# A change to a kernel

A Trainium2 kernel in Tile for eight cores. Each change is traced through the code before it is run; then its result is given, and at the end why.

## The inputs

From the reference program:

~~~python
kernel_name = 'mk_vit_tower_cls_d1_tok_img768_r4_4e0fca'
~~~

The reference program's inputs, by name, type and shape, before any split over the cores:

~~~text
x: bfloat16 [64, 224, 224, 3]
cls_tok: bfloat16 [1, 1, 192]
L0_tok_W: bfloat16 [192, 768]
L0_tok_b: bfloat16 [192]
L0_tok_cls_token: bfloat16 [1, 1, 192]
L0_tok_pos_embed: bfloat16 [1, 197, 192]
L0_attn_W_attn: bfloat16 [192, 576]
L0_attn_b_attn: bfloat16 [576]
L0_attn_W_proj: bfloat16 [192, 192]
L0_attn_b_proj: bfloat16 [192]
L0_ffn_phi: bfloat16 [64, 16, 192]
L0_ffn_ln_g: bfloat16 [64, 192]
L0_ffn_ln_b: bfloat16 [64, 192]
L0_ffn_w1: bfloat16 [64, 192, 384]
L0_ffn_b1: bfloat16 [64, 384]
L0_ffn_w2: bfloat16 [64, 384, 192]
L0_ffn_b2: bfloat16 [64, 192]
~~~

## The kernel

This version passes the check below.

~~~python
import numpy as np
from concourse import bass, mybir
FP32 = mybir.dt.float32
BF16 = mybir.dt.bfloat16
I32 = mybir.dt.int32
ACT = mybir.ActivationFunctionType
ALU = mybir.AluOpType
AX = mybir.AxisListType
NB = 8
S = 198
D = 192
H = 12
NE = 64
T = 99
TOK = ((0, T), (T, T))
EPS = 1e-5
SAFE_LO, SAFE_HI = 1e-14, 1e14
FORCE_SLOW = False
LAG = 3
NW = 3
def input_shard_spec():
    return {"x": (("core_a", "core_b", "hbm"), None, None, None)}
def kernel(tc, ins, outs):
    nc = tc.nc
    PE, V, A, G, SP = nc.tensor, nc.vector, nc.scalar, nc.gpsimd, nc.sync
    out = outs[0]
    x = ins["x"]
    from contextlib import ExitStack
    top = ExitStack()
    with top:
        const = top.enter_context(tc.tile_pool(name="const", bufs=1))
        keep = top.enter_context(tc.tile_pool(name="keep", bufs=1))
        wpool = top.enter_context(tc.tile_pool(name="wpool", bufs=1))
        w1s = [wpool.tile([128, 4, 2, 384], BF16, name=f"w1_{i}") for i in range(NW)]
        w2s = [wpool.tile([128, 4, 3, D], BF16, name=f"w2_{i}") for i in range(NW)]
        h = keep.tile([128, NB, 2, D], FP32, name="h")
        XsT = keep.tile([128, 2, NE, 16, NB], BF16, name="XsT")
        ET = keep.tile([128, 8, NB, S], BF16, name="ET")
        bT = keep.tile([96, 2, NE], BF16, name="bT")
        rc = keep.tile([128, NB, 2], FP32, name="rc")
        ident = const.tile([128, 128], BF16, name="ident")
        V.memset(ident[:], 1.0)
        G.affine_select(ident[:], ident[:], pattern=[[1, 128]], base=0, channel_multiplier=-1,
                        compare_op=ALU.is_equal, fill=0.0)
        eps = const.tile([128, 2], FP32, name="eps")
        V.memset(eps[:, 0:1], EPS)
        V.memset(eps[:, 1:2], 1e-6)
        A.preload_act_table_set("natural_log_exp_and_others")
        def rsqrt(dst, src, n, which=0):
            A.activation(dst, src, ACT.Ln, bias=eps[0:n, which:which + 1])
            A.activation(dst, dst, ACT.Exp, scale=-0.5)
        maskAB = const.tile([128, 2], FP32, name="maskAB")
        mtmp = const.tile([128, 4, 2, 16], BF16, name="mtmp")
        V.tensor_copy(mtmp[:], ident[:].rearrange("p (g i c) -> p g i c", g=4, i=2))
        V.tensor_reduce(maskAB[:], mtmp[:].rearrange("p g i c -> p i g c"), AX.XY, ALU.add)
        pa = ExitStack()
        with pa:
            wp = pa.enter_context(tc.tile_pool(name="wp", bufs=1))
            XT = wp.tile([128, 6, NB, S], BF16, name="XT")
            WT = wp.tile([128, 6, D], BF16, name="WT")
            pos = wp.tile([128, 2, D], FP32, name="pos")
            wa = wp.tile([128, 2, 576], BF16, name="wa")
            wpr = wp.tile([128, 2, D], BF16, name="wpr")
            phiT = wp.tile([128, 2, 1024], BF16, name="phiT")
            gT = wp.tile([96, 2, NE], FP32, name="gT")
            zr = wp.tile([128, NB, 2, H], FP32, name="zr")
            zd = wp.tile([128, NB, 8], FP32, name="zd")
            zc = wp.tile([128, NB, 2], FP32, name="zc")
            with tc.tile_pool(name="ld", bufs=1) as ld, \
                    tc.tile_pool(name="ldp", bufs=2, space=bass.MemoryType.PSUM) as ldp:
                wr0 = ld.tile([96, 2, 768], BF16, name="wr0")
                wr = ld.tile([96, 2, 768], BF16, name="wr")
                G.dma_start(out=wr0[:], in_=ins["L0_tok_W"][:, :].rearrange("(k p) f -> p k f", p=96))
                pr = ld.tile([128, 8, D], BF16, name="pr")
                G.dma_start(out=pr[:], in_=ins["L0_ffn_phi"][:, :, :].rearrange("n p d -> (n p) d").rearrange("(j q) d -> q j d", q=128))
                gb = ld.tile([64, 2, D], BF16, name="gb")
                G.dma_start(out=gb[:, 0, :], in_=ins["L0_ffn_ln_g"][:, :])
                G.dma_start(out=gb[:, 1, :], in_=ins["L0_ffn_ln_b"][:, :])
                xr = ld.tile([112, 16, 672], BF16, name="xr")
                xsrc = x[:, :, :, :].rearrange("b (i r) w c -> (b i) r (w c)", r=16)
                SP.dma_start(out=xr[:, 0:8, :], in_=xsrc[:, 0:8, :])
                SP.dma_start(out=xr[:, 8:16, :], in_=xsrc[:, 8:16, :])
                pp = ld.tile([128, 2, D], BF16, name="pp")
                pq = ld.tile([128, 2, D], BF16, name="pq")
                pe_in = ins["L0_tok_pos_embed"]
                V.memset(pq[:], 0.0)
                SP.dma_start(out=pp[0:1, 0, :], in_=ins["cls_tok"][0, :, :])
                SP.dma_start(out=pp[1:T, 0, :], in_=pe_in[0, 0:T - 1, :])
                SP.dma_start(out=pp[0:T, 1, :], in_=pe_in[0, T - 1:S - 1, :])
                SP.dma_start(out=pq[1:2, 0, :], in_=ins["L0_tok_cls_token"][0, :, :])
                tb = ins["L0_tok_b"][:]
                SP.dma_start(out=pq[2:T, 0, :], in_=tb[None, :].to_broadcast([T - 2, D]))
                SP.dma_start(out=pq[0:T, 1, :], in_=tb[None, :].to_broadcast([T, D]))
                for t in (wa, wpr, phiT):
                    V.memset(t[96:128], 0.0)
                G.dma_start(out=wa[0:96], in_=ins["L0_attn_W_attn"][:, :].rearrange("(k p) f -> p k f", p=96))
                G.dma_start(out=wa[96:97, 1, :], in_=ins["L0_attn_b_attn"][:][None, :])
                G.dma_start(out=wpr[0:96], in_=ins["L0_attn_W_proj"][:, :].rearrange("(k p) f -> p k f", p=96))
                G.dma_start(out=wpr[96:97, 1, :], in_=ins["L0_attn_b_proj"][:][None, :])
                V.tensor_tensor(pos[0:T], pp[0:T], pq[0:T], ALU.add)
                V.memset(XT[:, :, :, 0:2], 0.0)
                V.tensor_copy(wr[:].rearrange("q k (s c) -> q k s c", c=3), wr0[:].rearrange("q k (c s) -> q k s c", c=3))
                for k in range(6):
                    ps = ldp.tile([128, D], BF16, name="pst", tag="t")
                    for i in range(2):
                        PE.transpose(ps[:, 96 * i:96 * i + 96], wr[:, i, 128 * k:128 * k + 128], ident[0:96, 0:96])
                    V.tensor_copy(WT[:, k, :], ps[:])
                pf = ld.tile([96, 1024], FP32, name="pf")
                sq = ld.tile([96, 1024], FP32, name="sq")
                rn = ld.tile([96, 2, 16], FP32, name="rn")
                for i in range(2):
                    ps = ldp.tile([96, 1024], BF16, name="psp", tag="t")
                    for j in range(8):
                        PE.transpose(ps[:, 128 * j:128 * j + 128], pr[:, j, 96 * i:96 * i + 96], ident[:])
                    V.tensor_copy(pf[:], ps[:])
                    V.tensor_tensor(sq[:], pf[:], pf[:], ALU.mult)
                    V.tensor_reduce(rn[:, i, :], sq[:].rearrange("d (n p) -> d p n", p=16), AX.X, ALU.add)
                    rsqrt(rn[:, i, :], rn[:, i, :], 96, 1)
                    V.tensor_tensor(phiT[0:96, i, :].rearrange("d (n p) -> d n p", p=16),
                                    pf[:].rearrange("d (n p) -> d n p", p=16),
                                    rn[:, i, None, :].to_broadcast([96, 64, 16]), ALU.mult)
                psg = ldp.tile([96, 2, 2, NE], BF16, name="psg", tag="t")
                for a in range(2):
                    for i in range(2):
                        PE.transpose(psg[:, a, i, :], gb[:, a, 96 * i:96 * i + 96], ident[0:64, 0:64])
                V.tensor_copy(gT[:], psg[:, 0])
                V.tensor_copy(bT[:], psg[:, 1])
                xp = ld.tile([112, 2, 14, 384], BF16, name="xp")
                xv = xr[:].rearrange("q (a r) (w s) -> q a w r s", a=2, w=14)
                xd = xp[:].rearrange("q a w (r s) -> q a w r s", r=8)
                for half in range(2):
                    V.tensor_copy(xd[:, half, 0:8], xv[:, half, 0:8])
                    A.copy(xd[:, half, 8:14], xv[:, half, 8:14])
                n = 0
                for half in range(2):
                    for w2 in range(7):
                        ps = ldp.tile([128, 2, 3, 112], BF16, name="psx", tag="x")
                        for wi in range(2):
                            for c in range(3):
                                PE.transpose(ps[:, wi, c, :], xp[:, half, 2 * w2 + wi, 128 * c:128 * c + 128], ident[0:112, 0:112])
                        for wi in range(2):
                            w = 2 * w2 + wi
                            dst = XT[:, 3 * half:3 * half + 3, :, 2 + w:S:14]
                            src = ps[:, wi].rearrange("p c (b i) -> p c b i", b=NB)
                            if n % 2 == 0:
                                V.tensor_copy(dst, src)
                            else:
                                A.copy(dst, src)
                            n += 1
            wts = {}
            def load_w(gi):
                w1t, w2t = w1s[gi % NW], w2s[gi % NW]
                e0 = 4 * gi
                for e in range(4):
                    SP.dma_start(out=w1t[0:96, e], in_=ins["L0_ffn_w1"][e0 + e, :, :].rearrange("(k p) f -> p k f", p=96))
                SP.dma_start(out=w1t[96:97, :, 1, :], in_=ins["L0_ffn_b1"][e0:e0 + 4, :][None, :, :])
                for e in range(4):
                    SP.dma_start(out=w2t[:, e], in_=ins["L0_ffn_w2"][e0 + e, :, :].rearrange("(k p) f -> p k f", p=128))
                wts[gi] = (w1t, w2t)
            def phase_a(safe):
                pre = "s" if safe else "f"
                with tc.tile_pool(name=pre + "sb", bufs=2 if safe else 3) as sb, \
                        tc.tile_pool(name=pre + "cst", bufs=1) as cst, \
                        tc.tile_pool(name=pre + "st", bufs=4) as st, \
                        tc.tile_pool(name=pre + "pT", bufs=2, space=bass.MemoryType.PSUM) as pT, \
                        tc.tile_pool(name=pre + "pM", bufs=2, space=bass.MemoryType.PSUM) as pM, \
                        tc.tile_pool(name=pre + "pS", bufs=2, space=bass.MemoryType.PSUM) as pS:
                    NR, NP = 4, 3
                    xTs = [cst.tile([128, 2, S], BF16, name=f"xT{i}") for i in range(NR)]
                    aTs = [cst.tile([128, 2, S], BF16, name=f"aT{i}") for i in range(NR)]
                    x2Ts = [cst.tile([128, 2, S], BF16, name=f"x2T{i}") for i in range(NR)]
                    vs = [cst.tile([128, 2, H, 17], BF16, name=f"v{i}") for i in range(NR)]
                    x2s = [cst.tile([128, 2, 193], BF16, name=f"x2{i}") for i in range(NR)]
                    P0s = [cst.tile([128, H + 1, S], BF16, name=f"P0{i}") for i in range(NP)]
                    P1s = [cst.tile([128, H + 2, T], BF16, name=f"P1{i}") for i in range(NP)]
                    for t in xTs + aTs + x2Ts:
                        G.memset(t[96:128], 0.0)
                    for t in xTs + aTs:
                        G.memset(t[96:97, 1], 1.0)
                    for t in vs:
                        G.memset(t[0:T, :, :, 16:17], 1.0)
                    for t in x2s:
                        G.memset(t[0:T, :, 192:193], 1.0)
                    for t in P0s + P1s:
                        G.memset(t[0:T, H:, :], 0.0)
                    mvs = [cst.tile([128, 2, 2], FP32, name=f"mv{i}") for i in range(4)]
                    for t in mvs:
                        G.memset(t[:], 1.0)
                    cnt = [0]
                    def layernorm(dst, src):
                        mv = mvs[cnt[0] % 4]
                        cnt[0] += 1
                        s6 = st.tile([128, 2, 6], FP32, name="s6")
                        for t in range(2):
                            V.bn_stats(s6[0:T, t, :], src[:, t, :])
                        for t in range(2):
                            V.bn_aggr(mv[0:T, t, :], s6[0:T, t, :])
                        rs = st.tile([128, 2], FP32, name="rs")
                        rsqrt(rs[0:T], mv[0:T, :, 1], T)
                        for t in range(2):
                            V.tensor_scalar(dst[:, t, :], src[:, t, :], mv[0:T, t, 0:1], rs[0:T, t:t + 1],
                                                          ALU.subtract, ALU.mult)
                    def to_T(dst, src, ev):
                        ps = pT.tile([96, 2, 2, 100], BF16, name="psT", tag="t")
                        for t, (o, n) in enumerate(TOK):
                            for i in range(2):
                                PE.transpose(ps[:, i, t, 0:n], src[:, t, 96 * i:96 * i + 96], ident[0:n, 0:n])
                        ev(dst[0:96].rearrange("d i (t n) -> d i t n", t=2), ps[:, :, :, 0:T])
                    def image(b):
                        ps = pM.tile([128, 2, D], FP32, name="psE", tag="m")
                        for t, (o, n) in enumerate(TOK):
                            for k in range(6):
                                PE.matmul(ps[0:n, t, :], XT[:, k, b, o:o + n], WT[:, k, :], start=(k == 0), stop=(k == 5))
                        xn = sb.tile([128, 2, D], BF16, name="xn")
                        V.tensor_tensor(h[0:T, b], ps[0:T], pos[0:T], ALU.add)
                        layernorm(xn[0:T], h[0:T, b])
                        yield
                        xT = xTs[b % NR]
                        to_T(xT, xn[0:T], V.tensor_copy)
                        qab0 = sb.tile([128, 2, S], BF16, name="qab0")
                        qab1 = sb.tile([64, 2, S], BF16, name="qab1")
                        k0 = sb.tile([128, S], BF16, name="k0")
                        k1 = sb.tile([64, S], BF16, name="k1")
                        for qab, kk, c0, m in ((qab0, k0, 0, 128), (qab1, k1, 128, 64)):
                            ps = pM.tile([128, 2, S], FP32, name="psQ", tag="m")
                            for j in range(2):
                                for i in range(2):
                                    PE.matmul(ps[0:m, j, :], wa[:, i, 192 * j + c0:192 * j + c0 + m], xT[:, i, :],
                                              start=(i == 0), stop=(i == 1))
                            V.tensor_tensor(qab[:], ps[0:m, 0:1, :].to_broadcast([m, 2, S]),
                                            maskAB[0:m, :, None].to_broadcast([m, 2, S]), ALU.mult)
                            A.copy(kk[:], ps[0:m, 1, :])
                        vt = vs[b % NR]
                        ps = pM.tile([128, 2, D], FP32, name="psV", tag="m")
                        for t, (o, n) in enumerate(TOK):
                            for i in range(2):
                                PE.matmul(ps[0:n, t, :], xT[:, i, o:o + n], wa[:, i, 384:576], start=(i == 0), stop=(i == 1))
                        A.copy(vt[0:T, :, :, 0:16], ps[0:T].rearrange("q t (h d) -> q t h d", h=H))
                        yield
                        P0, P1 = P0s[b % NP], P1s[b % NP]
                        P0f, P1f = P0[:].rearrange("k h q -> k (h q)"), P1[:].rearrange("k h q -> k (h q)")
                        if not safe:
                            for pr_ in range(3):
                                s0 = pS.tile([128, 2, 512], FP32, name="s0", tag="s")
                                s1 = pS.tile([128, 2, 512], FP32, name="s1", tag="s")
                                for a in range(2):
                                    g = 2 * pr_ + a
                                    qab, kk = (qab0, k0) if g < 4 else (qab1, k1)
                                    r = 32 * (g % 4)
                                    PE.matmul(s0[0:T, a, 0:2 * S], kk[r:r + 32, 0:T], qab[r:r + 32, :, :], start=True, stop=True,
                                              tile_position=(r, 0))
                                for a in range(2):
                                    g = 2 * pr_ + a
                                    qab, kk = (qab0, k0) if g < 4 else (qab1, k1)
                                    r = 32 * (g % 4)
                                    PE.matmul(s1[0:T, a, 0:S], kk[r:r + 32, T:S], qab[r:r + 32, :, T:S], start=True, stop=True,
                                              tile_position=(r, 0))
                                hs = slice(4 * pr_, 4 * pr_ + 4)
                                A.activation(P0[0:T, hs, :].rearrange("k (a c) q -> k a (c q)", a=2), s0[0:T, :, 0:2 * S], ACT.Exp, scale=0.25)
                                A.activation(P1[0:T, hs, :].rearrange("k (a c) q -> k a (c q)", a=2), s1[0:T, :, 0:S], ACT.Exp, scale=0.25)
                                for dst in (P0[0:T, hs, 0:T], P1[0:T, hs, :]):
                                    G.affine_select(dst, dst, pattern=[[0, 4], [1, T]], base=0,
                                                    channel_multiplier=-1, compare_op=ALU.is_ge, fill=0.0)
                                if pr_ == 1:
                                    yield
                        else:
                            for hh in range(H):
                                g = hh // 2
                                qab, kk = (qab0, k0) if g < 4 else (qab1, k1)
                                r = 32 * (g % 4)
                                for t, (o, n) in enumerate(TOK):
                                    nk = o + n
                                    s0 = pS.tile([128, 512], FP32, name="s0", tag="s")
                                    PE.matmul(s0[0:n, 0:nk], qab[r:r + 32, hh % 2, o:o + n], kk[r:r + 32, 0:nk],
                                              start=True, stop=True, tile_position=(r, 0))
                                    sc = sb.tile([128, S], FP32, name="sc")
                                    V.tensor_copy(sc[0:n, 0:nk], s0[0:n, 0:nk])
                                    G.affine_select(sc[0:n, 0:nk], sc[0:n, 0:nk], pattern=[[-1, nk]], base=o,
                                                    channel_multiplier=1, compare_op=ALU.is_ge, fill=-3.0e38)
                                    mx = st.tile([128, 1], FP32, name="mx")
                                    V.tensor_reduce(mx[0:n], sc[0:n, 0:nk], AX.X, ALU.max)
                                    V.tensor_scalar(sc[0:n, 0:nk], sc[0:n, 0:nk], mx[0:n], None, ALU.subtract)
                                    pq_ = sb.tile([128, S], BF16, name="pq_")
                                    A.activation(pq_[0:n, 0:nk], sc[0:n, 0:nk], ACT.Exp, scale=0.25)
                                    pt = pT.tile([128, 2, 128], BF16, name="pt", tag="t")
                                    PE.transpose(pt[0:T, 0, 0:n], pq_[0:n, 0:T], ident[0:n, 0:n])
                                    V.tensor_copy(P0[0:T, hh, o:o + n], pt[0:T, 0, 0:n])
                                    if t == 1:
                                        PE.transpose(pt[0:T, 1, 0:n], pq_[0:n, T:S], ident[0:n, 0:n])
                                        V.tensor_copy(P1[0:T, hh, :], pt[0:T, 1, 0:n])
                        yield
                        ps = pM.tile([128, 2, H, 17], FP32, name="psO", tag="m")
                        for hh in range(H):
                            PE.matmul(ps[:, 0, hh, :], P0f[0:T, hh * S:hh * S + 128], vt[0:T, 0, hh, :], start=True, stop=True)
                        for hh in range(H):
                            PE.matmul(ps[:, 1, hh, :], P0f[0:T, hh * S + T:hh * S + T + 128], vt[0:T, 0, hh, :], start=True, stop=False)
                            PE.matmul(ps[:, 1, hh, :], P1f[0:T, hh * T:hh * T + 128], vt[0:T, 1, hh, :], start=False, stop=True)
                        at = sb.tile([128, 2, D], BF16, name="at")
                        V.reciprocal(zr[0:T, b], ps[0:T, :, :, 16])
                        V.tensor_tensor(at[0:T].rearrange("q t (h d) -> q t h d", h=H), ps[0:T, :, :, 0:16],
                                        zr[0:T, b, :, :, None].to_broadcast([T, 2, H, 16]), ALU.mult)
                        yield
                        aT = aTs[b % NR]
                        to_T(aT, at[0:T], V.tensor_copy)
                        ps = pM.tile([128, 2, D], FP32, name="psP", tag="m")
                        x2 = x2s[b % NR]
                        for t, (o, n) in enumerate(TOK):
                            for i in range(2):
                                PE.matmul(ps[0:n, t, :], aT[:, i, o:o + n], wpr[:, i, :], start=(i == 0), stop=(i == 1))
                        V.tensor_tensor(h[0:T, b], ps[0:T], h[0:T, b], ALU.add)
                        layernorm(x2[0:T, :, 0:D], h[0:T, b])
                        yield
                        x2T = x2Ts[b % NR]
                        to_T(x2T, x2[0:T, :, 0:D], V.tensor_copy)
                        E = sb.tile([128, 2, 1024], BF16, name="E")
                        for t, (o, n) in enumerate(TOK):
                            ps = pS.tile([128, 2, 512], FP32, name="psL", tag="s")
                            for j in range(2):
                                for i in range(2):
                                    PE.matmul(ps[0:n, j, :], x2T[:, i, o:o + n], phiT[:, i, 512 * j:512 * j + 512],
                                              start=(i == 0), stop=(i == 1))
                            if not safe:
                                A.activation(E[0:n, t, :], ps[0:n].rearrange("q j f -> q (j f)"), ACT.Exp, accum_out=zc[0:n, b, t:t + 1])
                            else:
                                mx = st.tile([128, 1], FP32, name="mx")
                                V.tensor_reduce(mx[0:n], ps[0:n], AX.XY, ALU.max, negate=True)
                                A.activation(E[0:n, t, :], ps[0:n].rearrange("q j f -> q (j f)"), ACT.Exp, bias=mx[0:n],
                                             accum_out=zc[0:n, b, t:t + 1])
                        yield
                        V.reciprocal(rc[0:T, b], zc[0:T, b])
                        for q in range(2):
                            pe_ = pT.tile([128, 4, 2, 100], BF16, name="psET", tag="t")
                            for j in range(4):
                                for t, (o, n) in enumerate(TOK):
                                    c = 128 * (4 * q + j)
                                    PE.transpose(pe_[:, j, t, 0:n], E[0:n, t, c:c + 128], ident[0:n, 0:n])
                            A.copy(ET[:, 4 * q:4 * q + 4, b, :].rearrange("s j (t n) -> s j t n", t=2), pe_[:, :, :, 0:T])
                        yield
                        Ed = E
                        if safe:
                            Ed = sb.tile([128, 2, 1024], BF16, name="Ed")
                            for j in range(8):
                                ps = pS.tile([128, 512], FP32, name="psLT", tag="s")
                                for i in range(2):
                                    PE.matmul(ps[:, 0:S], phiT[:, i, 128 * j:128 * j + 128], x2T[:, i, :], start=(i == 0), stop=(i == 1))
                                mx = st.tile([128, 1], FP32, name="mx")
                                V.tensor_reduce(mx[:], ps[:, 0:S], AX.X, ALU.max, negate=True)
                                edt = sb.tile([128, S], BF16, name="edt")
                                A.activation(edt[:], ps[:, 0:S], ACT.Exp, bias=mx[:])
                                pt = pT.tile([128, 2, 128], BF16, name="pt2", tag="t")
                                for t, (o, n) in enumerate(TOK):
                                    PE.transpose(pt[0:n, t, :], edt[:, o:o + n], ident[:])
                                    V.tensor_copy(Ed[0:n, t, 128 * j:128 * j + 128], pt[0:n, t, :])
                        for q in range(2):
                            yield
                            pst = pT.tile([96, 2, 4, 128], BF16, name="psXT", tag="t")
                            xs = sb.tile([128, 4, D], BF16, name="xs")
                            mv = st.tile([128, 4, 2], FP32, name="mv4")
                            pss = []
                            for u in range(2):
                                ps = pM.tile([128, 2, 256], FP32, name="psXs", tag="m")
                                pss.append(ps)
                                for v in range(2):
                                    c = 128 * (4 * q + 2 * u + v)
                                    for t, (o, n) in enumerate(TOK):
                                        PE.matmul(ps[:, v, 0:193], Ed[0:n, t, c:c + 128], x2[0:n, t, :], start=(t == 0), stop=(t == 1))
                                xr_ = sb.tile([128, 2, 193], BF16, name="xr_", tag="xr_", bufs=4)
                                A.copy(xr_[:], ps[:, :, 0:193])
                                s6 = st.tile([128, 2, 6], FP32, name="s6x")
                                for v in range(2):
                                    V.bn_stats(s6[:, v, :], xr_[:, v, 0:D])
                                for v in range(2):
                                    V.bn_aggr(mv[:, 2 * u + v, :], s6[:, v, :])
                                z = zd[:, b, 4 * q + 2 * u:4 * q + 2 * u + 2]
                                rs = st.tile([128, 2], FP32, name="rs2")
                                V.reciprocal(z, ps[:, :, 192])
                                V.tensor_tensor(rs[:], mv[:, 2 * u:2 * u + 2, 1], z, ALU.mult)
                                V.tensor_tensor(rs[:], rs[:], z, ALU.mult)
                                rsqrt(rs[:], rs[:], 128)
                                V.tensor_tensor(rs[:], rs[:], z, ALU.mult)
                                for v in range(2):
                                    V.tensor_scalar(xs[:, 2 * u + v, :], xr_[:, v, 0:D], rs[:, v:v + 1], None, ALU.mult)
                            for j in range(4):
                                for i in range(2):
                                    PE.transpose(pst[:, i, j, :], xs[:, j, 96 * i:96 * i + 96], ident[:])
                            es = slice(32 * q, 32 * q + 32)
                            dst = XsT[0:96, :, es, :, b]
                            V.tensor_tensor(dst, pst[:].rearrange("d i j (e p) -> d i (j e) p", p=16),
                                            gT[:, :, es, None].to_broadcast([96, 2, 32, 16]), ALU.mult)
                    if safe:
                        for b in range(NB):
                            for _ in image(b):
                                pass
                    else:
                        live, nxt, step = [], 0, 0
                        while live or nxt < NB:
                            if nxt < NB and step % LAG == 0:
                                live.append(image(nxt))
                                nxt += 1
                            step += 1
                            live = [g for g in live if next(g, 1) != 1]
            V.memset(zr[:], 1.0)
            V.memset(zc[:], 1.0)
            phase_a(False)
            for t in w1s:
                G.memset(t[96:128], 0.0)
            for gi in range(NW):
                load_w(gi)
            G.memset(XsT[96:128], 0.0)
            G.memset(XsT[96:97, 1], 1.0)
            with tc.tile_pool(name="chk", bufs=1) as ck:
                bad = ck.tile([128, 6], FP32, name="bad")
                scr = ck.tile([128, NB * 2 * H], FP32, name="scr")
                V.memset(bad[:], 0.0)
                nz = 0
                for zt, f in ((zr[:].rearrange("p b t h -> p (b t h)"), NB * 2 * H), (zd[:].rearrange("p b j -> p (b j)"), NB * 8),
                              (zc[:].rearrange("p b t -> p (b t)"), NB * 2)):
                    V.tensor_scalar(scr[:, 0:f], zt, SAFE_LO, 0.0, ALU.is_ge, ALU.add, accum_out=bad[:, nz:nz + 1])
                    V.tensor_scalar(scr[:, 0:f], zt, SAFE_HI, 0.0, ALU.is_le, ALU.add, accum_out=bad[:, nz + 1:nz + 2])
                    nz += 2
                good = ck.tile([128, 1], BF16, name="good")
                gs = ck.tile([128, 1], FP32, name="gs")
                V.tensor_reduce(gs[:], bad[:], AX.X, ALU.add)
                total = 2 * (NB * 2 * H + NB * 8 + NB * 2)
                V.tensor_scalar(good[:], gs[:], float(total) - 0.5, None, ALU.is_ge)
                one = ck.tile([128, 1], BF16, name="one")
                V.memset(one[:], 1.0)
                flag = ck.tile([1, 1], I32, name="flag")
                with tc.tile_pool(name="ckp", bufs=1, space=bass.MemoryType.PSUM) as ckp:
                    psf = ckp.tile([1, 1], FP32, name="psf")
                    PE.matmul(psf[:], good[:], one[:], start=True, stop=True)
                    V.tensor_copy(flag[:], psf[:])
                rv = nc.values_load(flag[0:1, 0:1], min_val=0, max_val=128)
                with tc.If(rv < (200 if FORCE_SLOW else 128)):
                    phase_a(True)
        with tc.tile_pool(name="fb", bufs=2) as fb, tc.tile_pool(name="fk", bufs=1) as fk, \
                tc.tile_pool(name="dr", bufs=4, space=bass.MemoryType.DRAM) as dr, \
                tc.tile_pool(name="pH", bufs=2, space=bass.MemoryType.PSUM) as pH, \
                tc.tile_pool(name="pY", bufs=2, space=bass.MemoryType.PSUM) as pY:
            b2 = fk.tile([128, NE, D], BF16, name="b2")
            SP.dma_start(out=b2[:], in_=ins["L0_ffn_b2"][:, :].rearrange("e d -> (e d)")[None, :].to_broadcast([128, NE * D]).rearrange("q (e d) -> q e d", d=D))
            Yd = fk.tile([128, 8, NB, D], BF16, name="Yd")
            mine = fk.tile([128, NB, 2, D], BF16, name="mine")
            every = nc.dram_tensor("every", [8, 128, NB * 2 * D], BF16)
            V.memset(mine[:], 0.0)
            Ysb = None
            for e2 in range(NE // 2):
                if e2 % 2 == 0 and e2 // 2 not in wts:
                    load_w(e2 // 2)
                w1t, w2t = wts[e2 // 2]
                if e2 % 2 == 0:
                    es = slice(2 * e2, 2 * e2 + 4)
                    xv = XsT[0:96, :, es].rearrange("d i e p b -> d i e (p b)")
                    (G if e2 % 4 else V).tensor_tensor(xv, xv, bT[:, :, es, None].to_broadcast([96, 2, 4, 128]), ALU.add)
                if e2 % 4 == 0:
                    Ysb = fb.tile([128, 8, D], BF16, name="Ysb")
                hp = pH.tile([128, 2, 512], FP32, name="hp")
                hg = fb.tile([128, 2, 3, 128], BF16, name="hg")
                for v in range(2):
                    e, l = 2 * e2 + v, (2 * e2 + v) % 4
                    for t in range(3):
                        for i in range(2):
                            PE.matmul(hp[:, v, 128 * t:128 * t + 128], w1t[:, l, i, 128 * t:128 * t + 128],
                                      XsT[:, i, e].rearrange("d p b -> d (p b)"), start=(i == 0), stop=(i == 1))
                A.activation(hg[:].rearrange("q v t r -> q v (t r)"), hp[:, :, 0:384], ACT.Gelu)
                yp = pY.tile([128, 2, 256], FP32, name="yp")
                for v in range(2):
                    l = (2 * e2 + v) % 4
                    for t in range(3):
                        PE.matmul(yp[:, v, 0:D], hg[:, v, t, :], w2t[:, l, t, :], start=(t == 0), stop=(t == 2))
                es = 2 * e2
                V.tensor_tensor(Ysb[:, es % 8:es % 8 + 2, :], yp[:, :, 0:D], b2[:, es:es + 2, :], ALU.add)
                if e2 % 4 == 3:
                    j = e2 // 4
                    yb = dr.tile([8, 16, NB, D], BF16, name="yb")
                    SP.dma_start(out=yb[:].rearrange("e p b d -> (p b) e d"), in_=Ysb[:])
                    SP.dma_start(out=Yd[:, j, :, :], in_=yb[:].rearrange("e p b d -> (e p) b d"))
            for b in range(NB):
                for t, (o, n) in enumerate(TOK):
                    yp = pY.tile([128, 512], FP32, name="yc", tag="yc")
                    for j in range(8):
                        PE.matmul(yp[0:n, 0:D], ET[:, j, b, o:o + n], Yd[:, j, b, :], start=(j == 0), stop=(j == 7))
                    V.scalar_tensor_tensor(mine[0:n, b, t, :], yp[0:n, 0:D], rc[0:n, b, t:t + 1], h[0:n, b, t, :], ALU.mult, ALU.add)
            from concourse.kernels.custom_comms.mesh import tile_mesh_allgather_device
            with tc.collective(replica_groups=[list(range(8))], shared_outs=[every[:, :, :]], sems=1) as cc:
                (recv,) = cc.sems
                inc = cc.remote_dma_broadcast_einops(every[:, :, :], mine[:].rearrange("q b t d -> q (b t d)"), remote_sem=recv, repeat="R p f -> S R p f")
                cc.wait_inc(recv, inc if isinstance(inc, int) else 16, acquire=[every[:, :, :]])
            ev = every[:, :, :].rearrange("r q (b t d) -> q r b t d", b=NB, t=2)
            for t, (o, n) in enumerate(TOK):
                for r in range(8):
                    SP.dma_start(out=out[8 * r:8 * r + 8, o:o + n, :].rearrange("b q d -> q b d"), in_=ev[0:n, r, :, t, :])
~~~

## The check

Each version is built for the chip and then run in the instruction-level simulator with its race detector on. The run must end, and the outputs must be finite and agree with the reference within bounds. A version can fail by a data race, a semaphore race, a deadlock, NaN or inf, wrong values, a read of memory that it has not written, or a refusal by the build. The simulator fills memory that was never written with NaN and refuses most reads of bytes that still belong to an earlier tile. Tile gives a tile its slot at its first write; tiles of one tag take their slots in the order in which the code first writes them, while other ready work may be reordered; a deadlock over slots is found when the kernel is built. The race detector takes semaphore waits and drains, with what follows from them, as order. Queue order serves between TensorE's matmuls and transposes, except in the row-tile case below; on another engine it does not order a compute instruction's write after an earlier compute instruction's read, whatever the distance. It also counts as data races, when nothing orders them, two engines on one PSUM bank and 32-partition quadrant, reads included; two matmuls from different row tiles of one tiling mode into one bank and quadrant; and two Pool instructions in which different Q7 cores both read or both write the same 16 partitions, the cores being counted from each operand's start partition. A wait on an engine's compute instruction covers its earlier compute instructions. Most reads of SBUF or PSUM bytes last written under another tensor's name are refused, padding included.

## Change 1, to the kernel above

~~~diff
--- before.py
+++ after.py
@@ -16,7 +16,7 @@
 EPS = 1e-5
 SAFE_LO, SAFE_HI = 1e-14, 1e14
 FORCE_SLOW = False
-LAG = 3
+LAG = 1
 NW = 3
 def input_shard_spec():
     return {"x": (("core_a", "core_b", "hbm"), None, None, None)}
@@ -159,7 +159,7 @@
                 wts[gi] = (w1t, w2t)
             def phase_a(safe):
                 pre = "s" if safe else "f"
-                with tc.tile_pool(name=pre + "sb", bufs=2 if safe else 3) as sb, \
+                with tc.tile_pool(name=pre + "sb", bufs=2) as sb, \
                         tc.tile_pool(name=pre + "cst", bufs=1) as cst, \
                         tc.tile_pool(name=pre + "st", bufs=4) as st, \
                         tc.tile_pool(name=pre + "pT", bufs=2, space=bass.MemoryType.PSUM) as pT, \
@@ -261,8 +261,6 @@
                                 for dst in (P0[0:T, hs, 0:T], P1[0:T, hs, :]):
                                     G.affine_select(dst, dst, pattern=[[0, 4], [1, T]], base=0,
                                                     channel_multiplier=-1, compare_op=ALU.is_ge, fill=0.0)
-                                if pr_ == 1:
-                                    yield
                         else:
                             for hh in range(H):
                                 g = hh // 2
@@ -326,8 +324,8 @@
                                 V.tensor_reduce(mx[0:n], ps[0:n], AX.XY, ALU.max, negate=True)
                                 A.activation(E[0:n, t, :], ps[0:n].rearrange("q j f -> q (j f)"), ACT.Exp, bias=mx[0:n],
                                              accum_out=zc[0:n, b, t:t + 1])
-                        yield
                         V.reciprocal(rc[0:T, b], zc[0:T, b])
+                        yield
                         for q in range(2):
                             pe_ = pT.tile([128, 4, 2, 100], BF16, name="psET", tag="t")
                             for j in range(4):
@@ -335,7 +333,6 @@
                                     c = 128 * (4 * q + j)
                                     PE.transpose(pe_[:, j, t, 0:n], E[0:n, t, c:c + 128], ident[0:n, 0:n])
                             A.copy(ET[:, 4 * q:4 * q + 4, b, :].rearrange("s j (t n) -> s j t n", t=2), pe_[:, :, :, 0:T])
-                        yield
                         Ed = E
                         if safe:
                             Ed = sb.tile([128, 2, 1024], BF16, name="Ed")
@@ -351,35 +348,35 @@
                                 for t, (o, n) in enumerate(TOK):
                                     PE.transpose(pt[0:n, t, :], edt[:, o:o + n], ident[:])
                                     V.tensor_copy(Ed[0:n, t, 128 * j:128 * j + 128], pt[0:n, t, :])
+                        mv = st.tile([128, 8, 2], FP32, name="mv8")
+                        s6 = st.tile([128, 8, 6], FP32, name="s6x")
+                        xrs = []
+                        z = zd[:, b, :]
+                        for u in range(4):
+                            ps = pM.tile([128, 2, 256], FP32, name="psXs", tag="m")
+                            for v in range(2):
+                                c = 128 * (2 * u + v)
+                                for t, (o, n) in enumerate(TOK):
+                                    PE.matmul(ps[:, v, 0:193], Ed[0:n, t, c:c + 128], x2[0:n, t, :], start=(t == 0), stop=(t == 1))
+                            xr_ = sb.tile([128, 2, D], BF16, name="xr_", tag=f"xr_{u}", bufs=2)
+                            xrs.append(xr_)
+                            A.copy(xr_[:], ps[:, :, 0:D])
+                            V.reciprocal(z[:, 2 * u:2 * u + 2], ps[:, :, 192])
+                            for v in range(2):
+                                V.bn_stats(s6[:, 2 * u + v, :], xr_[:, v, :])
+                            for v in range(2):
+                                V.bn_aggr(mv[:, 2 * u + v, :], s6[:, 2 * u + v, :])
+                        rs = st.tile([128, 8], FP32, name="rs8")
+                        V.tensor_tensor(rs[:], mv[:, :, 1], z, ALU.mult)
+                        V.tensor_tensor(rs[:], rs[:], z, ALU.mult)
+                        rsqrt(rs[:], rs[:], 128)
+                        V.tensor_tensor(rs[:], rs[:], z, ALU.mult)
+                        yield
                         for q in range(2):
-                            yield
                             pst = pT.tile([96, 2, 4, 128], BF16, name="psXT", tag="t")
                             xs = sb.tile([128, 4, D], BF16, name="xs")
-                            mv = st.tile([128, 4, 2], FP32, name="mv4")
-                            pss = []
-                            for u in range(2):
-                                ps = pM.tile([128, 2, 256], FP32, name="psXs", tag="m")
-                                pss.append(ps)
-                                for v in range(2):
-                                    c = 128 * (4 * q + 2 * u + v)
-                                    for t, (o, n) in enumerate(TOK):
-                                        PE.matmul(ps[:, v, 0:193], Ed[0:n, t, c:c + 128], x2[0:n, t, :], start=(t == 0), stop=(t == 1))
-                                xr_ = sb.tile([128, 2, 193], BF16, name="xr_", tag="xr_", bufs=4)
-                                A.copy(xr_[:], ps[:, :, 0:193])
-                                s6 = st.tile([128, 2, 6], FP32, name="s6x")
-                                for v in range(2):
-                                    V.bn_stats(s6[:, v, :], xr_[:, v, 0:D])
-                                for v in range(2):
-                                    V.bn_aggr(mv[:, 2 * u + v, :], s6[:, v, :])
-                                z = zd[:, b, 4 * q + 2 * u:4 * q + 2 * u + 2]
-                                rs = st.tile([128, 2], FP32, name="rs2")
-                                V.reciprocal(z, ps[:, :, 192])
-                                V.tensor_tensor(rs[:], mv[:, 2 * u:2 * u + 2, 1], z, ALU.mult)
-                                V.tensor_tensor(rs[:], rs[:], z, ALU.mult)
-                                rsqrt(rs[:], rs[:], 128)
-                                V.tensor_tensor(rs[:], rs[:], z, ALU.mult)
-                                for v in range(2):
-                                    V.tensor_scalar(xs[:, 2 * u + v, :], xr_[:, v, 0:D], rs[:, v:v + 1], None, ALU.mult)
+                            for j in range(4):
+                                V.tensor_scalar(xs[:, j, :], xrs[2 * q + j // 2][:, j % 2, :], rs[:, 4 * q + j:4 * q + j + 1], None, ALU.mult)
                             for j in range(4):
                                 for i in range(2):
                                     PE.transpose(pst[:, i, j, :], xs[:, j, 96 * i:96 * i + 96], ident[:])
~~~

### Trace

1. Hunks in order.
 - `LAG = 1`: image stagger in the fast driver loop.
 - `bufs=2` for pool `sb` in both variants: the fast one falls from 3, the safe one stays at 2.
 - The yield at `pr_ == 1` goes: score segment.
 - `V.reciprocal(rc...)` moves before the yield; the yield after ET goes.
 - The Xs stage becomes one loop over `u in range(4)`: tiles `mv8`, `s6x` [128,8,6], `rs8`, tags `xr_0`..`xr_3` with two buffers each and width D, PSUM tag "m"; one rsqrt on 8 columns.
 - The q loop now only scales, transposes and multiplies by `gT`.

2. Schedule. Yields now split an image into eight segments: 0 embed and norm, 1 q/k/v, 2 scores, 3 O, 4 projection and x2, 5 E, 6 ET and Xs, 7 scaling. With `LAG = 1`, image b runs segment s at step b+s, older images first. At step 0 image 0 is in segment 0; at step 7 images 0..7 occupy segments 7..0; at step 14 image 7 is in segment 7.

3. Does any ring wrap too soon? `xTs` and `aTs` live inside one segment. `vs` is written at b+1 and read at b+3; image b+4 rewrites it at b+5. `x2s` is written at b+4 and read through b+6; the rewrite is at b+8. `x2Ts` stays inside segment 5. `P0s` (3 deep) is written at b+2 and read at b+3; the rewrite is at b+5. `mvs` is read within its own layernorm call. Every rewrite follows the last read in code order, so Tile's tracked dependencies cover it.

4. Can two buffers of `sb` deadlock in the fast pass? `xn` is written at b and read at b+1; image b+2 writes at b+2. `qab0`: b+1 to b+2, next claim b+3. `at`: b+3 to b+4. `E`: b+5 to b+6, reclaimed at b+7. `xr_u`: b+6 to b+7, reclaimed by b+2 at b+8. `rs8` has four slots and lives one step. Each claim needs only a release whose readers are earlier in the code, so no cycle over slots forms.

5. PSUM. "t" takes 2 banks, "m" 2 (psXs is 2 x 256 x 4 = 2048 B), "s" two tiles of 4096 B, that is 4 banks: 8 in all, unchanged. In the u loop the third `psXs` waits on the first, whose readers `A.copy(xr_[:], ps[:, :, 0:D])` and `V.reciprocal(z[:, 2 * u:2 * u + 2], ps[:, :, 192])` are already traced. Those readers share a bank on two engines; Tile serialises a same-bank pair within a tensor, so the collision the Trainium skill's PSUM page describes does not arise.

6. Indices. For u = 0, c is 0 and 128; for u = 3, 768 and 896, up to column 1024. `mv` rows 0..7 are all filled before `mv[:, :, 1]` is read, `z` likewise. For q = 1, j = 3: `xrs[3][:, 1, :]` and `rs[:, 7:8]`. The arithmetic per column is var·z·z, rsqrt, times z, as before. Values hold.

7. Space. Fast `sb` shrinks. Safe `sb` does not: its count was already 2, while `xr_` goes from 4 x 772 B to 4 tags x 2 x 768 = 6144 B. The safe variant is traced under `tc.If` whatever the flag does, so its space must exist at build. Does it still fit beside `const`, `keep`, `wpool`, `wp` and `chk`?

8. Bytes per partition, unpadded, during `phase_a(True)`.
 - const: 256+8+8+256 = 528.
 - keep: h 12288, XsT 32768, ET 25344, bT 256, rc 64 = 70720.
 - wpool: 3 x (6144+4608) = 32256.
 - wp: 19008+2304+1536+2304+768+4096+512+768+256+64 = 31616.
 - Sum so far: 135120.
 - cst: 12 x 792 = 9504, v 4 x 816 = 3264, x2 4 x 772 = 3088, P0 3 x 5148 = 15444, P1 3 x 2772 = 8316, mv 64 = 39680.
 - sb pairs: xn 768, qab0 792, qab1 792, k0 396, k1 396, at 768, E 4096, xs 1536, sc 792, pq_ 396, Ed 4096, edt 396 = 15224, doubled 30448; plus xr 6144 = 36592.
 - st: (48+8+4+64+192+32) x 4 = 1392.
 - chk: 24+768+2+4+2+4 = 804.
 - Total: 135120+39680+36592+1392+804 = 213588.

9. The Trainium skill's SBUF page gives 224 KiB active less 16 KiB of descriptor scratch, about 208 KiB, which is 212992 B. The total exceeds it by 596 B before padding. With each tile rounded up to 32 B: 135168 + cst 40064 + sb 2 x 15328 + 6144 = 36800 + st 416 x 4 = 1664 + chk 928 = 214624, over by 1632.

10. Does the same count agree with the passing version? Its safe `sb` is 30656 + 4 x 800 = 33856, st is 256 x 4 = 1024: 135168+40064+33856+1024+928 = 211040, which is 1952 B under. The growth is 2944 in `sb` and 640 in `st`, 3584 B, more than that slack. The count is consistent with the base building and the change not fitting.

11. Could another pool be gone by then? The `ld` and fast pools have closed; `pa` is still open, since the `chk` block sits inside it, and `wpool` and `keep` close only at the end. Nothing else is released. The fast pass itself needs about 135168+40064+19200+6144+1536 = 202112 B and fits.

12. Weighing. Order, slots, banks, indices and values all hold in steps 3 to 6. The one fault is space in the safe variant, met at build on every schedule, if the usable limit is the 212992 B stated as approximate. The forecast is a refusal by the build for lack of SBUF; the narrow margin leaves some doubt.

Verdict before the run: the build refuses it (chance of passing: 27 in 100).

### Result

The version was refused by the build.

~~~text
ValueError: Not enough space for pool "scst" with 39.125 kb per partition, max_allocated=0 in MemoryType.SB. There was 39 kb per partition left
Pool allocated at kernel.py:187
~~~

## Trying a fix

Steps 7 to 10 found this: pool "scst" needs the 40064 B counted there, 39.125 kb, and 39 kb is left. That is 128 B short; "sst" then wants 1664 B, so 1792 B must go. One buffer per `xr_{u}` tag in the safe variant returns 3072 B.

~~~diff
--- before.py
+++ after.py
@@ -359,5 +359,5 @@
                                 for t, (o, n) in enumerate(TOK):
                                     PE.matmul(ps[:, v, 0:193], Ed[0:n, t, c:c + 128], x2[0:n, t, :], start=(t == 0), stop=(t == 1))
-                            xr_ = sb.tile([128, 2, D], BF16, name="xr_", tag=f"xr_{u}", bufs=2)
+                            xr_ = sb.tile([128, 2, D], BF16, name="xr_", tag=f"xr_{u}", bufs=1 if safe else 2)
                             xrs.append(xr_)
                             A.copy(xr_[:], ps[:, :, 0:D])
~~~

The safe `sb` falls by 4 x 768 = 3072 B, so `cst` and `st` fit with about 1280 B over. The safe pass runs one image at a time: the next `A.copy` into a tag waits on `bn_stats` and `tensor_scalar` reads already traced, so no cycle forms. The fast pass keeps two buffers. The risk left is a fault in the regrouped schedule that the refusal hid; steps 3 to 6 found none. Chance of passing: 91 in 100.

The patched version passed the check.

The run confirms that the safe variant now fits at build and that the version meets the whole check; it was not run on a chip. It does not confirm the 1280 B left over. The patch cures the fault for the check and gives up, in the safe pass alone, the overlap of one image's `A.copy` into a tag with the previous image's reads. `bufs=1` on the safe `Ed` would free 4096 B, untested.

## Why change 1 failed

Every pool must fit in what the pools still open leave; the message and the trace's space count show it. `phase_a(True)` is traced under `tc.If` whatever the flag, so its pools count too. Before the change, one `xr_` tag with `bufs=4` and smaller `st` tiles kept the safe variant 1792 B inside that room, by the padded sums and the message.

On a chip. The build refuses this version, so no program exists and nothing reaches a chip.

The trace in hindsight. Step 7 raised the deciding question, and steps 8 to 10 answered it. Step 9's "over by 1632" measures against 212992 B; the message, with the trace's own padded sums, puts the usable space near 212832 B, so the lack for `cst` and `st` together was 1792 B. Step 10's 1952 B of slack rests on the same limit and is likewise 1792 B; its comparison with the growth of 3584 B holds. The refusal comes at `cst`, before `st`. That settles step 12's doubt about the approximate limit. The pass of the patched version supports steps 3 to 6 in the simulator; its fast path is unchanged from the refused version.

To carry over. When a change splits a tag, enlarges a tile or adds buffers, add up the padded bytes with every enclosing pool still open. Where the code is traced more than once, do so for each variant, even one that runs only under `tc.If`. A buffer cut that spares only the fast variant pays for nothing in the slow one.
